# A change to a kernel

A Trainium2 kernel in raw Bass. Each change is traced through the code before it is run; then its result is given, and at the end why.

## The inputs

From the reference program:

~~~python
kernel_name = 'mk_xattn_ffn_d2_seqx_r4_2d2a1c'
~~~

The reference program's inputs, by name, type and shape:

~~~text
x: float32 [8, 256, 256]
ctx_1024: float32 [8, 256, 256]
L0_xattn_igate_w: float32 [8, 768]
L0_xattn_igate_b: float32 [8]
L0_xattn_fgate_w: float32 [8, 768]
L0_xattn_fgate_b: float32 [8]
L0_xattn_norm_w: float32 [256]
L0_ffn_Wg: float32 [256, 32]
L0_ffn_W1: float32 [32, 256, 128]
L0_ffn_W2: float32 [32, 128, 256]
L0_ffn_W3: float32 [32, 256, 128]
L0_ffn_Ws1: float32 [256, 256]
L0_ffn_Ws2: float32 [256, 256]
L0_ffn_Ws3: float32 [256, 256]
L1_xattn_pe: float32 [512, 64]
L1_xattn_W_in: float32 [256, 256]
L1_xattn_b_in: float32 [256]
L1_xattn_g_ln: float32 [256]
L1_xattn_beta_ln: float32 [256]
L1_xattn_Wp1: float32 [64, 320]
L1_xattn_bp1: float32 [320]
L1_xattn_Wp2: float32 [320, 256]
L1_xattn_bp2: float32 [256]
L1_xattn_a: float32 [1]
L1_xattn_g1: float32 [256]
L1_xattn_be1: float32 [256]
L1_xattn_W1a: float32 [256, 512]
L1_xattn_b1a: float32 [512]
L1_xattn_W1b: float32 [512, 256]
L1_xattn_b1b: float32 [256]
L1_xattn_g2: float32 [256]
L1_xattn_be2: float32 [256]
L1_xattn_W2a: float32 [256, 512]
L1_xattn_b2a: float32 [512]
L1_xattn_W2b: float32 [512, 256]
L1_xattn_b2b: float32 [256]
L1_ffn_w_router: float32 [256, 8]
L1_ffn_w_gating: float32 [256, 8]
L1_ffn_w_gate: float32 [8, 256, 1024]
L1_ffn_w_up: float32 [8, 256, 1024]
L1_ffn_w_down: float32 [8, 1024, 256]
~~~

## The kernel

This version passes the check below. Parts that the changes do not touch are left out, as marked.

~~~python
import concourse.bass as bass
from concourse import mybir
from contextlib import ExitStack
F32 = mybir.dt.float32
F32R = mybir.dt.float32r
BF16 = mybir.dt.bfloat16
U32 = mybir.dt.uint32
I32 = mybir.dt.int32
ALU = mybir.AluOpType
ACT = mybir.ActivationFunctionType
AXX = mybir.AxisListType.X
P = 128
B, SEQ, D = 8, 256, 256
NT = B * SEQ // P
NH, DH = 8, 32
E0, TOPK = 32, 4
CAP = 4 * (B * SEQ * TOPK) // E0
E1 = 8
NF = 192
STACKS = 4
# ... lines 21 to 23 left out
UW = 3 * BLK
# ... lines 25 to 29 left out
TILES = B * SEQ * TOPK // P + E0
PAIRS = TILES // 2
EW = 3 * D
RING = 6
SLOT = (3, 4, 5, 0, 1, 2)
FAR = float(1 << 20)
# ... lines 36 to 44 left out
def build(nc, dram, out_d):
    ctx = ExitStack()
    with ctx:
# ... lines 48 to 50 left out
        start, end = {}, {}
        def at(name, shape, dt=F32, off=None):
            n = 2 if dt == BF16 else 4
            for s in shape[1:]:
                n *= s
            n = (n + 63) // 64 * 64
            if off is None:
                off = top[0]
                top[0] += n
            start[name], end[name] = off, off + n
            return nc.alloc_sbuf_tensor_at(name, shape, dt, offset=off)
        x = at("x", [P, NT, D])
        dcw = at("dcw", [P, NT, D])
        ya = at("ya", [P, NT, D])
        xn = at("xn", [P, NT, D])
        xTH = at("xTH", [P, 2, NT * P], F32R)
# ... lines 67 to 96 left out
        tilen = at("tilen", [P, TILES])
# ... lines 98 to 114 left out
        wg1H, wg1L = wg1HL[:, 0, :, :], wg1HL[:, 1, :, :]
        vext = at("vext", [P, NT, NH, DH + 2])
        maskT = at("maskT", [P, 384], BF16)
        idb = at("idb", [P, P], BF16)
        gbias = at("gbias", [P, 1])
        aT = at("aT", [P, 2, 64])
        eE = at("eE", [P, 2, 64])
        den2 = at("den2", [P, 2, NH, 2])
        mean = at("mean", [P, 2, 2, NH])
        var = at("var", [P, B, 2, NH])
        rstd = at("rstd", [P, B, 2, NH])
        alog = at("alog", [P, 1])
        ea = at("ea", [P, 1])
        nl = at("nl", [P, 4])
        wnd = at("wnd", [P, 4])
        eS = at("eS", [P, 3, EW])
        assert top[0] - base <= ARENA, top[0] - base
# ... lines 132 to 137 stand in the diff
        gateW = at("gateW", [P, 4, B, P], F32, start["wH"])
        cx = at("cx", [P, NT, D], F32, end["gateW"])
        Dm = at("Dm", [P, 2, 384], F32, end["cx"])
        Cm = at("Cm", [P, 3, 384], F32, end["Dm"])
        gwt = at("gwt", [P, 6, 16], F32, start["Cm"])
        rg = at("rg", [P, 256], F32, start["sc0"])
        r1 = at("r1", [P, 256], F32, end["rg"])
        r2 = at("r2", [P, 256], F32, end["r1"])
        r3 = at("r3", [P, 256], F32, end["r2"])
        rF = at("rF", [P, 256], F32, end["r3"])
        rM = at("rM", [P, 256], F32, end["rF"])
        AE = at("AE", [P, 256], F32, end["rM"])
        ones = at("ones", [P, 256], F32, end["AE"])
        MHL = at("MHL", [P, 384], F32R, end["ones"])
        id2 = at("id2", [P, 64], F32R, end["MHL"])
        hC = at("hC", [P, B, 512], F32, start["xn"])
        xnA = at("xnA", [P, 4, D], F32, start["xn"])
# ... lines 155 to 157 left out
        fH = at("fH", [P, 2, 2, BLK], F32R, start["eS"])
# ... lines 159 to 169 left out
        assert end["fH"] <= end["eS"] and end["fL0"] <= end["xn"] and end["u8"] <= end["sc2"] and end["oT"] <= end["tri"]
        eHL = at("eHL", [P, RING, 2, EW], F32R, start["wS"])
        assert end["eHL"] <= end["wL"]
        eFlat = eHL[:, :, :, :].rearrange("p r a c -> p (r a c)")
        xl = at("xl", [P, 4, 2, D], F32, start["ya"])
# ... lines 175 to 183 left out
        lgT = at("lgT", [E0, NT * P], F32, start["vext"] + 4 * 4 * D)
        yg = at("yg", [P, 4, TOPK, D], F32, start["vext"])
        assert end["yg"] <= end["vext"] and end["lgT"] <= end["vext"]
# ... lines 187 to 191 left out
        FW = at("FW", [P, 4, 4, P], F32, start["wH"] + 4 * UW)
        ut = at("ut", [P, 2, 2, NH], F32, start["tF"])
        one = at("one", [2, P], F32R, end["ut"])
        zHL = at("zHL", [2, D], F32R, start["eS"] + 4 * 8 * D)
        kc = at("kc", [P, 5], F32, end["one"])
        FZ = at("FZ", [P, 6, P], F32, end["kc"])
        tc = at("tc", [P, 16], F32, end["FZ"])
        ended = at("ended", [P, E0], F32, end["tc"])
        sixths = at("sixths", [P, 5], F32, end["ended"])
        Win = at("Win", [P, 2, D], F32, end["FW"])
        peT = at("peT", [64, 512], F32, end["Win"])
        Wp1 = at("Wp1", [64, 320], F32, end["peT"])
        Wp2 = at("Wp2", [P, 3, D], F32, end["Wp1"])
        h1T = at("h1T", [P, 3, 512], F32, end["Wp2"])
        wf = at("wf", [P, 4, D], F32, start["vext"])
        hQ = at("hQ", [P, 2, 512], F32, start["h1T"] + 4096)
        WF = at("WF", [P, 8, D], F32, start["eS"])
        WG = at("WG", [P, 8, D], F32, start["hF"])
        tv = at("tv", [P, 4, 512], F32, start["vext"])
        PR = at("PR", [P, 512], F32, end["tv"])
        PI = at("PI", [P, 512], F32, end["PR"])
# ... lines 213 to 219 stand in the diff
            return ctx.enter_context(nc.semaphore(name))
        ident_loaded = sem("ident_loaded")
        gw_loaded = sem("gw_loaded")
        x_loaded = [sem("x0_loaded"), sem("x1_loaded")]
        ctx_loaded = sem("ctx_loaded")
        const_loaded = sem("const_loaded")
        conv_loaded = sem("conv_loaded")
        first_loaded = sem("first_loaded")
        inverse_loaded = sem("inverse_loaded")
        filter_moved = sem("filter_moved")
        stage_loaded = [sem("stage0_loaded"), sem("stage1_loaded")]
        out_stored = sem("out_stored")
        norm_done = sem("norm_done")
        dve_step = sem("dve_step")
        pool_step = sem("pool_step")
        act_step = sem("act_step")
        gatew_done = sem("gatew_done")
        id2_done = sem("id2_done")
        vext_done = sem("vext_done")
        mixT_done = sem("mixT_done")
        mixT_copied = sem("mixT_copied")
        gates_done = sem("gates_done")
# ... lines 242 to 246 left out
        rows_done = sem("rows_done")
        rowsT_done = sem("rowsT_done")
        rowsT_copied = sem("rowsT_copied")
        k_high = sem("k_high")
        k_low = sem("k_low")
        q_high = sem("q_high")
        q_low = sem("q_low")
        k_stored = [sem(f"k{g}_stored") for g in range(4)]
        q_stored = [sem(f"q{g}_stored") for g in range(4)]
        stack_loaded = [sem(f"stack{i}_loaded") for i in range(STACKS)]
        qk_done = sem("qk_done")
# ... lines 258 to 311 left out
        kp_d = nc.dram_tensor("k_parts", (2, P, 2, NT * P), F32, kind="Internal").ap()
        qp_d = nc.dram_tensor("q_parts", (2, P, 2, NT * P), F32, kind="Internal").ap()
# ... lines 314 to 318 left out
        zero_done = sem("zero_done")
# ... lines 320 to 341 left out
        up_done = sem("up_done")
        silu_done = sem("silu_done")
        mul_done = sem("mul_done")
        h_high = sem("h_high")
        shared_low = sem("shared_low")
        h_low = sem("h_low")
        down_done = sem("down_done")
        evac_done = sem("evac_done")
        block = ctx.enter_context(nc.Block())
        def wait(eng, s, value):
            if not (isinstance(value, int) and value <= 0):
                eng.wait_ge(s, value)
        def wait_low(eng, value):
            if not isinstance(value, int) or value > U8:
                eng.wait_ge(h_low, value - U8)
            elif value > 0:
                eng.wait_ge(shared_low, value)
# ... lines 359 to 364 stand in the diff
        def slot_rows(n):
            i = n % YG
            return yg[:, i, :, :] if i < 4 else ya[:, 4 * i - 8:4 * i - 4, :]
        def blocks(t, slot, plain):
            v = t[:, slot, :].rearrange("p (a c) -> p a c", c=BLK)
            return v[:, 0:3:2, :] if plain else v
        @block.sync
        def _(sp):
            xv = dram["x"].rearrange("b (h p) d -> p (b h) d", p=P)
            cv = dram["ctx"].rearrange("b (h p) d -> p (b h) d", p=P)
            sp.dma_start(ident[:, :], dram["ident"]).then_inc(ident_loaded, 16)
            sp.dma_start(cx[:, :, :], cv).then_inc(ctx_loaded, 16)
            for i in range(2):
                sp.dma_start(x[:, 8 * i:8 * i + 8, :], xv[:, 8 * i:8 * i + 8, :]).then_inc(x_loaded[i], 16)
            sp.dma_start(bcv[:, :, :], dram["bcv"]).then_inc(const_loaded, 16)
            def load(u, slot, src, plain=False):
                wait(sp, w_low, u - 1)
                sp.dma_start(blocks(wS, slot, plain), src.rearrange("p (a c) -> p a c", c=BLK)).then_inc(stage_loaded[slot], 16)
            def store_parts(to, g, signal):
                for i in range(2):
                    sp.dma_start(to[i, :, :, g * 512:(g + 1) * 512], f32(parts[:, i, :, g * 512:(g + 1) * 512])).then_inc(signal, 16)
            def load_stack(j):
                b, c = j // 2, j % 2
                if j >= STACKS:
                    sp.wait_ge(qk_done, 4 * (j - STACKS + 1))
                sp.wait_ge(k_stored[b // 2], 32)
                sp.wait_ge(q_stored[b // 2], 32)
                for a, (of, order) in enumerate(((kp_d, (0, 1, 0)), (qp_d, (0, 0, 1)))):
# ... lines 393 to 417 stand in the diff
            sp.dma_start(sS[:, :], dram["w0"][0]).then_inc(stage_loaded[0], 16)
            sp.wait_ge(zeros_stored, 16 * (TILES * D // UW))
            sp.wait_ge(filter_moved, 1)
            sp.wait_ge(up_done, 8)
            for i in range(2):
                sp.dma_start(rawA[:, i, :, :], dram["wab"][i].rearrange("p (a c) -> p a c", c=BLK)).then_inc(first_loaded, 16)
            for e in range(E0):
                wait(sp, ew_ready, e - 2)
                sp.dma_start(eS[:, e % 3, :], dram["wr"][e]).then_inc(estage_loaded[e % 3], 16)
            sp.wait_ge(tile_done, TILES + 1)
            for i in range(2):
                sp.dma_start(blocks(wS, 1 - i, True), dram["wab"][2 + i].rearrange("p (a c) -> p a c", c=BLK)).then_inc(stage_loaded[1 - i], 16)
            sp.wait_ge(bias_moved, 1)
            with sp.Fori(0, N_L1 // 2) as it:
                load(it * 2 + U_L1, 1, dram["w1"][bass.ds(it * 2, 1)].rearrange("a p c -> (a p) c"))
                load(it * 2 + U_L1 + 1, 0, dram["w1"][bass.ds(it * 2 + 1, 1)].rearrange("a p c -> (a p) c"))
            ov = out_d.rearrange("b (h p) d -> p (b h) d", p=P)
            for g in range(4):
                sp.wait_ge(evac_done, 4 * (M_L1 + 4 * N_L1) - 16 + 4 * (g + 1))
                sp.dma_start(ov[:, 4 * g:4 * g + 4, :], x[:, 4 * g:4 * g + 4, :]).then_inc(out_stored, 16)
            sp.wait_ge(out_stored, 64)
        @block.vector
        def _(dve):
            steps = [0]
            def link(ins):
                steps[0] += 1
                ins.then_inc(dve_step, 1)
                dve.wait_ge(dve_step, steps[0])
            def statistics(src, g):
                for n in range(4 * g, 4 * g + 4):
                    last = dve.bn_stats(st[:, n, :], src[:, n, :])
# ... lines 449 to 456 left out
            def spreads(src, groups):
                for g in groups:
                    statistics(src, g)
# ... lines 460 to 471 left out
            for k, v in enumerate((-0.5, 1.0 / DH, EPS, 1e-6, -1.0)):
                dve.memset(kc[:, k:k + 1], v)
            link(dve.memset(ones[:, :], 1.0))
            dve.tensor_copy(one[:, :], ones[0:2, 0:P]).then_inc(ones_set, 1)
            dve.wait_ge(ones_set, 1)
            dve.memset(vext[:, :, :, DH:DH + 1], 1.0)
            dve.wait_ge(ctx_loaded, 16)
            link(dve.tensor_copy(vext[:, :, :, 0:DH], cx[:, :, :].rearrange("p n (h d) -> p n h d", h=NH)))
            for i in range(2):
                dve.wait_ge(x_loaded[i], 16)
                for g in (2 * i, 2 * i + 1):
                    statistics(x, g)
            for n in range(NT):
                last = dve.bn_aggr(mv[:, n, :], st[:, n, :])
            link(last)
            widen(range(4))
# ... lines 488 to 503 stand in the diff
            link(dve.scalar_tensor_tensor(r1[64:, :], rg[64:, :], 0.0, r3[64:, :], ALU.min, ALU.subtract))
            dve.tensor_tensor_scan(rF[64:, :], ones[64:, :], r1[64:, :], 0.0, ALU.mult, ALU.add).then_inc(logf_done, 1)
            dve.wait_ge(logf_moved, 1)
            link(dve.tensor_tensor(AE[0:64, :], rg[0:64, :], rF[0:64, :], ALU.subtract))
            link(dve.tensor_tensor_scan(rM[0:64, :], AE[0:64, :], AE[0:64, :], -3.0e38, ALU.max, ALU.max))
            link(dve.tensor_tensor(r3[0:64, :], rF[0:64, :], rM[0:64, :], ALU.add))
            dve.tensor_scalar(AE[64:, :], r3[0:64, :], -1.0, None, ALU.mult)
            link(dve.tensor_scalar(r1[0:64, :], rM[0:64, :], -1.0, None, ALU.mult))
            link(dve.tensor_copy(MHL[0:64, P:], r1[0:64, :]))
            link(dve.tensor_tensor(r2[0:64, :], r1[0:64, :], f32(MHL[0:64, P:]), ALU.subtract))
            dve.tensor_copy(MHL[0:64, 0:P], r1[0:64, P:])
            dve.tensor_copy(MHL[64:, 0:P], r2[0:64, P:])
            dve.tensor_copy(MHL[64:, P:], r2[0:64, :]).then_inc(rows_done, 1)
            def split_gates():
                dve.wait_ge(const_loaded, 11 * 16)
                link(dve.tensor_copy(wg0H[:, :, :], wg0[:, :, :]))
                link(dve.tensor_tensor(wg0L[:, :, :], wg0[:, :, :], f32(wg0H[:, :, :]), ALU.subtract))
                link(dve.tensor_copy(wg1H[:, :, :], wg1[:, :, :]))
                dve.tensor_tensor(wg1L[:, :, :], wg1[:, :, :], f32(wg1H[:, :, :]), ALU.subtract).then_inc(gate_split, 1)
                low = cmp8[0:2, :, :].rearrange("p e j -> p (e j)")
                link(dve.tensor_copy(zHL[:, :], bcv[0:2, 3, :]))
                link(dve.tensor_tensor(low, bcv[0:2, 3, :], f32(zHL[:, :]), ALU.subtract))
# ... lines 526 to 534 stand in the diff
                    c = c.unsqueeze(len(c.shape))
                return c.to_broadcast(shape)
            den = den2[:, :, :, 0]
            def head_work(b, part):
                o = ps[:, 4 + 2 * (b % 2):6 + 2 * (b % 2), 0:NH * (DH + 2)].rearrange("p s (h d) -> p s h d", h=NH)
                if part == 0:
                    dve.wait_ge(pv_done, 8 * (b + 1))
                    link(dve.tensor_copy(den2[:, :, :, :], o[:, :, :, DH:DH + 2]))
                    dve.tensor_tensor(hC[:, b, :].rearrange("p (s h d) -> p s h d", s=2, h=NH), o[:, :, :, 0:DH],
                                      den2[:, :, :, 1].unsqueeze(3).to_broadcast([P, 2, NH, DH]), ALU.subtract).then_inc(head_read, 1)
                if part == 1:
                    link(dve.scalar_tensor_tensor(den, den, -1.0, den, ALU.mult, ALU.max))
                    link(dve.tensor_tensor(den, den, eE[:, :, 8 * b:8 * b + 8], ALU.max))
                    link(dve.tensor_scalar(den, den, 1e-6, DEN_MAX, ALU.add, ALU.min))
                    link(dve.scalar_tensor_tensor(mean[:, b % 2, :, :], den, EPS, den, ALU.mult, ALU.mult))
                if part == 2:
                    dve.wait_ge(head_squared, b + 1)
                    q = hQ[:, b % 2, :].rearrange("p (s h d) -> p s h d", s=2, h=NH)
                    link(dve.tensor_reduce(var[:, b, :, :], q, AXX, ALU.add))
                    dve.tensor_tensor(var[:, b, :, :], var[:, b, :, :], mean[:, b % 2, :, :], ALU.add).then_inc(head_var, 1)
            def filter_rows():
                dve.wait_ge(window_done, 2)
                dve.wait_ge(pos2_done, 1)
                p2 = ps[:, 6:8, :].rearrange("p a (c d) -> p (a c) d", d=D)
                link(dve.tensor_tensor(wf[:, :, :], p2, bcv[:, 6:7, :].to_broadcast([P, 4, D]), ALU.add))
                for k in range(4):
                    last = dve.tensor_scalar(wf[:, k, :], wf[:, k, :], wnd[:, k:k + 1], None, ALU.mult)
                last.then_inc(filt_done, 1)
            for i in range(B * NH):
                dve.wait_ge(qk_done, i + 1)
                dve.wait_ge(decay_done, i + 1)
                wait(dve, pv_done, i - 2)
# ... lines 567 to 572 stand in the diff
                    head_work(b - 2, 2)
                if b in (4, 6) and i % 8 in (5, 6, 7):
                    first = 2 * (b - 4)
                    dve.wait_ge(head_added, b - 2)
                    if i % 8 < 7:
                        for n in range(first + 2 * (i % 8 - 5), first + 2 * (i % 8 - 4)):
                            last = dve.bn_stats(st[:, n, :], x[:, n, :])
                    else:
                        for n in range(first, first + 4):
                            last = dve.bn_aggr(mv[:, n, :], st[:, n, :])
                    link(last)
            def turned_high_low(g):
                for c in range(2):
                    j = 2 * g + c
                    dve.wait_ge(xT_copied, j + 1)
                    dve.tensor_tensor(xTM[:, c, g * 512:(g + 1) * 512], ps[:, TURNED[j % 4], :], f32(xTH[:, c, g * 512:(g + 1) * 512]),
                                      ALU.subtract).then_inc(xT_low, 1)
# ... lines 590 to 593 left out
            pair = hC[:, B - 2:B, :].rearrange("p b (g d) -> p (b g) d", d=DH)
# ... lines 595 to 601 left out
            link(dve.tensor_tensor(pair, pair, y.rearrange("p b s h -> p (b s h)").unsqueeze(2).to_broadcast([P, 4 * NH, DH]), ALU.mult))
# ... lines 603 to 638 left out
            link(dve.tensor_scalar(cmp8[:, 0, :], tilen[:, 0:8], float(P), None, ALU.mult))
# ... lines 640 to 642 left out
            link(dve.tensor_reduce(m1, lg, AXX, ALU.max))
            dve.tensor_tensor(sc0[:, :, :], lg, bc(m1, E0), ALU.subtract).then_inc(shifted_done, 1)
# ... lines 645 to 662 left out
            link(dve.tensor_reduce(rt[:, 0, :], ps[:, 3, :].rearrange("p (n e) -> p e n", n=NT), AXX, ALU.add))
            link(dve.tensor_scalar(rt[:, 0, :], rt[:, 0, :], float(CAP), None, ALU.min))
            link(dve.tensor_tensor(cmp8[:, :, :], rt[:, 0, :].unsqueeze(2).to_broadcast([P, E0, 8]), cmp8[:, :, :], ALU.is_gt))
            link(dve.tensor_reduce(rt[:, 1, :], cmp8[:, :, :], AXX, ALU.add))
            link(dve.tensor_tensor_scan(rt[:, 2, :], rt[:, 3, :], rt[:, 1, :], 0.0, ALU.mult, ALU.add))
            link(dve.tensor_tensor(rt[:, 3, :], rt[:, 2, :], rt[:, 1, :], ALU.subtract))
            link(dve.tensor_scalar(rt[:, 3, :], rt[:, 3, :], float(P), None, ALU.mult))
            dve.wait_ge(counts_done, 2)
            ranks = ps[:, 4, :].rearrange("p (n e) -> p n e", n=NT)
            link(dve.tensor_scalar(sc3[:, :, :], ranks, float(CAP), FAR, ALU.is_ge, ALU.mult))
# ... lines 673 to 675 left out
            for k in range(TOPK):
# ... lines 677 to 679 left out
                link(dve.tensor_reduce(slk[:, :, k], sc1[:, :, :], AXX, ALU.add))
# ... lines 681 to 684 left out
            link(dve.tensor_reduce(m1, sc0[:, :, :], AXX, ALU.add))
# ... lines 686 to 688 left out
            def table_columns():
                e, slot, t = (tc[0:TILES, k:k + 1] for k in (1, 2, 3))
                link(dve.tensor_scalar(ended[0:TILES, :], rt[0:TILES, 2, :], tc[0:TILES, 0:1], None, ALU.is_le))
                link(dve.tensor_reduce(e, ended[0:TILES, :], AXX, ALU.add))
                link(dve.tensor_scalar(e, e, float(E0 - 1), None, ALU.min))
                link(dve.tensor_scalar(sixths[0:TILES, :], tc[0:TILES, 4:9], e, None, ALU.is_le))
                link(dve.tensor_reduce(t, sixths[0:TILES, :], AXX, ALU.add))
                link(dve.scalar_tensor_tensor(slot, t, -float(RING), e, ALU.mult, ALU.add))
                link(dve.tensor_scalar(t, slot, 3.0, -6.0, ALU.is_ge, ALU.mult))
                link(dve.tensor_tensor(slot, slot, t, ALU.add))
                dve.tensor_scalar(slot, slot, 3.0, float(2 * EW // 256), ALU.add, ALU.mult).then_inc(cols_done, 1)
# ... lines 700 to 739 left out
            for i in range(8):
                step(i, i % 2, 0)
                dve.wait_ge(h_high, i + 1)
                dve.tensor_tensor(hL[:, i % 2, :], hF[:, i % 2, :], f32(hH[:, i % 2, :]), ALU.subtract).then_inc(shared_low, 1)
# ... lines 744 to 757 left out
            for n in range(6):
# ... lines 759 to 761 left out
                def w(first, step):
                    return WG[:, 2 * first + fh:8:2 * step, :].unsqueeze(2).to_broadcast([P, 4 // step, 2, D])
# ... lines 764 to 766 left out
                link(dve.tensor_tensor(tv[:, 0::2, :], tv[:, 0::2, :], tv[:, 1::2, :], ALU.subtract))
# ... lines 768 to 774 left out
            def tile_low(q, b):
                dve.wait_ge(tT_high, q + 1)
                wait(dve, tU_done, q - 1)
                dve.tensor_tensor(hL[:, b, :], ps[:, b, :], f32(hH[:, b, :]), ALU.subtract).then_inc(tT_low, 1)
# ... lines 779 to 783 left out
            def hidden_low(q, b):
                dve.wait_ge(tH_high, q + 1)
                wait(dve, tile_done, pairs_done(q - 1))
                dve.tensor_tensor(rhL[:, b, :, :], ps[:, 4 + b, 0:D].rearrange("p (t c) -> p t c", t=2), f32(rhH[:, b, :, :]),
                                  ALU.subtract).then_inc(tH_low, 1)
# ... lines 789 to 796 left out
            def body(it, first=False, last=False):
                for j in range(4):
# ... lines 799 to 804 left out
                    if not (first and j == 0):
                        ring = (j + 3) % 4
                        filled = it if j else it - 1
                        tile_out(q - 1, (j + 1) % 2, ring, None if first or (isinstance(filled, int) and filled < 1) else filled * 16)
            body(0, first=True)
# ... lines 810 to 839 left out
            def spread(kind, g):
                if kind == "A":
                    dve.wait_ge(combined, 4 * g + 4)
                statistics(ya if kind == "B" else x, g)
# ... lines 844 to 870 left out
            def turned_low(kind, g, only=(0, 1), bank=2):
                for c in only:
                    dve.wait_ge(xT_copied, 8 + 2 * turn(kind, g) + c + 1)
                    dve.tensor_tensor(xTL[:, c, g * 512:(g + 1) * 512], ps[:, bank + c, :], f32(xTH[:, c, g * 512:(g + 1) * 512]),
                                      ALU.subtract).then_inc(xT_low, 1)
            def ffn_low(kind, g, c):
                n = FIRST + 4 * BLOCKS.index((kind, g)) + c
                dve.wait_ge(silu_done, n + 1)
                dve.tensor_tensor(hL[:, n % 2, :], hF[:, n % 2, :], f32(hH[:, n % 2, :]), ALU.subtract).then_inc(h_low, 1)
            def block_out(kind, g):
# ... lines 881 to 884 left out
                for t in range(4):
                    n = 4 * g + t
                    acc = ps[:, 4 + 2 * (pos % 2) + t // 2, (t % 2) * D:(t % 2 + 1) * D]
                    if kind == "A":
                        dve.scalar_tensor_tensor(ya[:, n, :], x[:, n, :], scl[:, 0, n:n + 1], acc, ALU.mult, ALU.add).then_inc(evac_done, 1)
# ... lines 890 to 892 left out
            def gated(g):
                for n in range(4 * g, 4 * g + 4):
                    dve.scalar_tensor_tensor(ya[:, n, :], ya[:, n, :], ofs[:, 0, n:n + 1], dcw[:, n, :], ALU.add, ALU.mult).then_inc(block_added, 1)
                dve.wait_ge(block_added, 4 * g + 4)
            def weight_low(kind, i):
# ... lines 898 to 900 left out
                for k in range(2):
                    c = slice(k * D, (k + 1) * D)
                    dve.scalar_tensor_tensor(low[:, 0, c], raw[:, 0, c], cols[:, gain + k:gain + k + 1], f32(high[:, 0, c]), ALU.mult, ALU.subtract)
                dve.tensor_tensor(low[:, 1, :], raw[:, 1, :], f32(high[:, 1, :]), ALU.subtract).then_inc(w_low, 1)
            def router_shift(bank, first, count, order):
                r = slice(first, first + count)
# ... lines 907 to 913 left out
                link(dve.tensor_reduce(sm[:, r, :], s1v, AXX, ALU.max))
                link(dve.tensor_tensor(s1v, s1v, sm[:, r, :].unsqueeze(3).to_broadcast([P, count, 2, E1]), ALU.subtract))
                dve.tensor_scalar(s1v[:, :, 1, :], s1v[:, :, 1, :], 10.0, None, ALU.mult).then_inc(shifted_done, 1)
            def router_weights(first, count, order):
                r = slice(first, first + count)
# ... lines 919 to 921 left out
                link(dve.tensor_reduce(sm[:, r, :], s1v, AXX, ALU.add))
# ... lines 923 to 925 left out
                link(dve.tensor_reduce(sm2[:, r], s2, AXX, ALU.add))
# ... lines 927 to 933 left out
            link(dve.tensor_tensor(bh[:, :, :], bcv[:, 0:2, :], f32(bf[:, :, :]), ALU.subtract))
# ... lines 935 to 1049 left out
            def expert_low(it, local):
                n, b = it * 16 + (8 * U_L1 + local), local % 2
                dve.wait_ge(h_high, n + 1 - PLAIN)
                dve.tensor_tensor(hL[:, b, :], hF[:, b, :], f32(hH[:, b, :]), ALU.subtract).then_inc(h_low, 1)
# ... lines 1054 to 1062 left out
            def body(it, first=False):
                for local in range(16):
# ... lines 1065 to 1067 left out
                    elif not first:
                        mixed(it - 1, (local + 13) // 2, (local + 13) % 2)
                    expert_low(it, local)
                    if first and local == 0:
                        router_shift(5, 8, 4, 2)
                        turned_low("L", 3, bank=6)
                    if first and local == 1:
                        router_shift(6, 12, 4, 3)
                    if first and local == 2:
                        router_weights(8, 8, 2)
            body(0, first=True)
# ... lines 1079 to 1083 left out
        def _(act):
            act.dma_start(gwt[:, :, :], dram["gw"]).then_inc(gw_loaded, 16)
            for t, n in ((gbias, "gbias"), (maskT, "maskT"), (cols, "cols"), (iot, "iot"), (tilen, "tilen"), (tri, "tri"), (wg0, "wg0"),
                         (wg1, "wg1"), (alog, "alog"), (nl, "nl")):
# ... lines 1088 to 1091 left out
            for j in range(8):
                mix_copy(j, kT[:, j % 2, (j // 2) * 512:(j // 2 + 1) * 512])
            act.wait_ge(mixT_copied, 8)
            for j in range(8):
                cols_ = slice((j // 2) * 512, (j // 2 + 1) * 512)
                act.activation(parts[:, 0, j % 2, cols_], kT[:, j % 2, cols_], ACT.Identity).then_inc(k_high, 1)
            for j in range(8):
                mix_copy(8 + j, qT[:, j % 2, (j // 2) * 512:(j // 2 + 1) * 512])
            act.wait_ge(const_loaded, 11 * 16)
            act.activation(ea[:, :], gbias[:, :], ACT.Exp)
            act.wait_ge(gates_done, 1)
# ... lines 1103 to 1115 left out
            def square(b):
                act.wait_ge(head_read, b + 1)
                wait(act, head_var, b - 1)
                act.activation(hQ[:, b % 2, :], hC[:, b, :], ACT.Square, scale=float(DH) ** -0.5).then_inc(head_squared, 1)
            def normalise_rows(g):
                act.wait_ge(rows_scaled, g // 2 + 1)
                for n in range(4 * g, 4 * g + 4):
                    act.activation(xn[:, n, :], x[:, n, :], ACT.Identity, scale=rs[:, n:n + 1], bias=sd[:, n:n + 1]).then_inc(rows_normed, 1)
            def turned_rows(g):
                for c in range(2):
                    j = 2 * g + c
                    act.wait_ge(xT_done, j + 1)
                    act.activation(xTH[:, c, g * 512:(g + 1) * 512], ps[:, TURNED[j % 4], :], ACT.Identity).then_inc(xT_copied, 1)
# ... lines 1129 to 1153 left out
            act.activation(wnd[:, :], nl[:, :], ACT.Exp, scale=ea[:, :]).then_inc(window_done, 1)
# ... lines 1155 to 1243 left out
            def body(it, first=False, last=False, loads=4):
                for j in range(4):
# ... lines 1246 to 1253 left out
                    if not (first and j < 2):
                        store_pair(q - 2, (j + 2) % 4)
            body(0, first=True)
# ... lines 1257 to 1262 left out
            def normalise(kind, g):
                src, dst = {"A": (x, xnA), "B": (ya, xnB), "L": (x, xnL)}[kind]
# ... lines 1265 to 1268 left out
                for t in range(4):
                    n = 4 * g + t
                    act.activation(dst[:, t, :], src[:, n, :], ACT.Identity, scale=scl[:, j, n:n + 1],
                                   bias=ofs[:, j, n:n + 1]).then_inc(normed[kind], 1)
            def turned(kind, g, only=(0, 1), bank=2):
                i = TURNS.index((kind, g))
                for c in only:
                    act.wait_ge(xT_done, 8 + 2 * i + c + 1)
                    act.activation(xTH[:, c, g * 512:(g + 1) * 512], ps[:, bank + c, :], ACT.Identity).then_inc(xT_copied, 1)
# ... lines 1278 to 1299 left out
            def exponentials(first, count, shifts):
                s1 = sc0[:, first:first + count, 0:16]
# ... lines 1302 to 1367 left out
                if local == 10 and not last:
                    split_high(it * 2 + (U_L1 + 2), 1, it * 16 + 16 * (U_L1 // 2 + 1))
            for local in range(16):
                expert_silu(0, local, False)
                if local == 1:
                    turned("L", 3, bank=6)
                if local == 3:
                    exponentials(8, 8, 3)
            with act.Fori(1, N_L1 // 2 - 1) as it:
                for local in range(16):
                    expert_silu(it, local, False)
            for local in range(16):
                expert_silu(N_L1 // 2 - 1, local, True)
        @block.gpsimd
        def _(pool):
            steps = [0]
            def link(ins):
# ... lines 1385 to 1391 stand in the diff
            pool.tensor_tensor(id2[:, :], ident[:, 0:64], ident[:, 64:128], ALU.add).then_inc(id2_done, 1)
            link(pool.memset(gateW[:, :, :, :], 0.0))
            pool.wait_ge(gw_loaded, 16)
            link(pool.tensor_tensor(gwt[:, 2:4, :], gwt[:, 2:4, :], gwt[:, 4:6, :], ALU.add))
            for b in range(B):
# ... lines 1397 to 1411 stand in the diff
                hc = hC[:, b, :].rearrange("p (g d) -> p g d", d=DH)
                pool.wait_ge(head_var, b + 1)
                v = var[:, b, :, :].rearrange("p s h -> p (s h)")
                link(pool.tensor_tensor(rstd[:, b, :, :].rearrange("p s h -> p (s h)"), v, kc[:, 0:1].to_broadcast([P, 2 * NH]), ALU.pow))
                link(pool.tensor_tensor(hc, hc, rows_of(rstd[:, b, :, :]), ALU.mult))
                h2 = hC[:, b, :].rearrange("p (s d) -> p s d", s=2)
                link(pool.tensor_tensor(h2, h2, bcv[:, 2:3, :].to_broadcast([P, 2, D]), ALU.mult))
                pool.tensor_tensor(x[:, 2 * b:2 * b + 2, :], x[:, 2 * b:2 * b + 2, :], h2, ALU.add).then_inc(head_added, 1)
                pool.wait_ge(head_added, b + 1)
            for b in range(B - 2):
                finish(b)
            def split_low(u, slot, plain=False):
                pool.wait_ge(w_high, u + 1)
                pool.tensor_tensor(blocks(wL, slot, plain), blocks(wS, slot, plain), f32(blocks(wH, slot, plain)),
                                   ALU.subtract).then_inc(w_low, 1)
            def low(n, b):
                pool.wait_ge(h_high, n + 1)
                pool.tensor_tensor(hL[:, b, :], hF[:, b, :], f32(hH[:, b, :]), ALU.subtract).then_inc(h_low, 1)
            def split_expert(e):
                high, low_ = eHL[:, SLOT[e % RING], 0, :], eHL[:, SLOT[e % RING], 1, :]
                if e >= RING:
                    pool.wait_ge(tile_done, pool.value_load(ptab[0:1, e - RING:e - RING + 1], min_val=1, max_val=TILES + 1))
                pool.wait_ge(estage_loaded[e % 3], e // 3 * 16 + 16)
                pool.tensor_tensor(high, eS[:, e % 3, :], zcol[:, :].to_broadcast([P, EW]), ALU.add).then_inc(ew_high, 1)
                pool.wait_ge(ew_high, e + 1)
                pool.tensor_tensor(low_, eS[:, e % 3, :], f32(high), ALU.subtract).then_inc(ew_ready, 1)
            pool.wait_ge(probs_done, 1)
            pool.wait_ge(w_high, 1)
            pool.tensor_tensor(sL[:, :], sS[:, :], f32(sH[:, :]), ALU.subtract).then_inc(w_low, 1)
            pool.wait_ge(zeros_stored, 16 * (TILES * D // UW))
            def scatter(count):
                for _ in range(count):
# ... lines 1444 to 1446 left out
                    pool.indirect_dma_start(xs_d, bass.IndirectOffsetOnAxis(ap=idS[:, n, k:k + 1], axis=0), xn[:, n, :], None,
# ... lines 1448 to 1480 left out
            def add_residual(g):
                pool.wait_ge(scaled["B"], g + 1)
                t = x[:, 4 * g:4 * g + 4, :]
                pool.tensor_tensor(t, t, ya[:, 4 * g:4 * g + 4, :], ALU.add).then_inc(residual_added, 1)
# ... lines 1485 to 1498 left out
        def _(pe):
# ... lines 1500 to 1502 left out
            def mix_turned(src, j):
                g, c = j % 8 // 2, j % 2
                wait(pe, mixT_copied, j - 3)
                for t in range(4):
                    last = pe.transpose(ps[:, j % 4, t * P:(t + 1) * P], src[:, 4 * g + t, c * P:(c + 1) * P], ident[:, :])
                last.then_inc(mixT_done, 1)
            def gates(src, b, first):
                for k in range(2):
                    last = pe.matmul(ps[:, 4, 0:SEQ], gateW[:, first + k, b, :], src[:, k, b * SEQ:(b + 1) * SEQ],
                                     start=first == 2 and b == 0 and k == 0, stop=first == 0 and b == B - 1 and k == 1, skip_group_check=True)
# ... lines 1513 to 1519 left out
            for b in range(B):
                gates(kT, b, 2)
            for g in range(5):
                if g < 4:
                    pe.wait_ge(norm_done, 4 * g + 4)
                    mix_turned(xn, 8 + 2 * g)
                    mix_turned(xn, 9 + 2 * g)
                if g > 0:
                    pe.wait_ge(mixT_copied, 8 + 2 * g)
                    gates(qT, 2 * g - 2, 0)
                    last = gates(qT, 2 * g - 1, 0)
            last.then_inc(gates_done, 1)
# ... lines 1532 to 1534 left out
            pe.wait_ge(rows_done, 1)
# ... lines 1536 to 1539 left out
            pe.wait_ge(vext_done, 1)
            pe.wait_ge(rowsT_copied, 1)
            def scores(i):
                j = i // 4
                k, q = (stack(j)[0:3 * DH, a, i % 4, :] for a in range(2))
                wait(pe, mixed_done, i - 1)
                if i % 4 == 0:
                    pe.wait_ge(stack_loaded[j % STACKS], 96 * (j // STACKS + 1))
                pe.matmul(ps[:, i % 2, P:384], k[:, 0:P], q, start=True, stop=True)
                pe.matmul(ps[:, i % 2, 0:P], k[:, P:], q[:, P:], start=True, stop=True).then_inc(qk_done, 1)
                wait(pe, decay_done, i - 1)
                spare(2 + i % 2, 2)
                pe.matmul(ps[:, 2 + i % 2, 0:256], idb[:, :], maskT[:, 0:256], start=True, stop=False, skip_group_check=True)
                pe.matmul(ps[:, 2 + i % 2, 0:384], id2[:, i:i + 1].to_broadcast([P, P]), MHL[:, :], start=False, stop=True,
                          skip_group_check=True).then_inc(arg_done, 1)
            def values(i):
                b, h = i // NH, i % NH
# ... lines 1557 to 1562 stand in the diff
                pe.matmul(o1, Cm[:, i % 3, 0:P], vext[:, 2 * b + 1, h, :], start=False, stop=True).then_inc(pv_done, 1)
            for i in range(B * NH):
                scores(i)
                if i >= 2:
                    values(i - 2)
            values(B * NH - 2)
            values(B * NH - 1)
            def turn_rows(g):
                pe.wait_ge(rows_normed, 4 * g + 4)
                pe.wait_ge(head_read, B - 1)
                for c in range(2):
                    j = 2 * g + c
                    wait(pe, xT_low, j - 3)
                    for t in range(4):
                        last = pe.transpose(ps[:, TURNED[j % 4], t * P:(t + 1) * P], xn[:, 4 * g + t, c * P:(c + 1) * P], ident[:, :])
                    last.then_inc(xT_done, 1)
            def logits_turned(g):
# ... lines 1580 to 1583 left out
                for k in range(2):
                    for a, w in ((xTH, wg0H), (xTM, wg0H), (xTH, wg0L)):
# ... lines 1586 to 1593 left out
            def filter_part(lt):
                first = 256 * (lt % 2) + lt // 2
                for k in range(3):
                    rows = P if k < 2 else 64
                    last = pe.matmul(ps[:, 6 + lt // 2, (lt % 2) * D:(lt % 2 + 1) * D], h1T[0:rows, k, first:first + 255:2],
                                     Wp2[0:rows, k, :], start=k == 0, stop=k == 2)
                return last
            def context_part(b):
# ... lines 1602 to 1607 left out
                for r in range(2):
                    for k in range(2):
                        last = pe.matmul(ps[:, bank, r * D:(r + 1) * D], kT[:, k, b * SEQ + r:(b + 1) * SEQ:2], Win[:, k, :],
# ... lines 1611 to 1645 left out
            for e in range(2):
                for f in range(4):
                    for k in range(2):
                        last = pe.matmul(ps[:, 6 * e + f // 2, (f % 2) * D:(f % 2 + 1) * D], FW[:, 2 * e + k, f, :],
# ... lines 1650 to 1664 left out
            def up(n, local, u, slot, muls):
# ... lines 1666 to 1671 left out
                for half in range(2 if muls is not None else 1):
                    q = 0
                    for k in range(2):
                        col = half * BLK + k * D + c * P
                        for w, s, v in ((wH, sH, xTH), (wL, sL, xTH), (wH, sH, xTM if slot is None else xTL)):
# ... lines 1677 to 1722 left out
            def inverse(n):
                qs = BLOCKS6[n]
                pe.wait_ge(prod_dve, n + 1)
                for j, q in enumerate(qs):
# ... lines 1727 to 1730 left out
                    for h in range(2):
                        for ri, src in enumerate((PR, PI)):
                            last = pe.matmul(ps[:, 4 + 2 * (q % 2) + h, :], GI[rows, 2 * ri + fh, h * P:(h + 1) * P], src[rows, :],
# ... lines 1734 to 1757 left out
            def place(v):
                return (v & 0x1F00).with_bounds(min_val=0, max_val=2 * EW * (RING - 1))
# ... lines 1760 to 1813 left out
            def turn(kind, g, idle=0, bank=2):
                i = TURNS.index((kind, g))
                src = {"A": xnA, "B": xnB, "L": xnL}[kind]
# ... lines 1817 to 1819 left out
                for c in range(2):
                    for t in range(4):
                        last = pe.transpose(ps[:, bank + c, t * P:(t + 1) * P], src[:, t, c * P:(c + 1) * P], ident[:, :])
                    last.then_inc(xT_done, 1)
            def ffn_up(kind, g, c):
# ... lines 1825 to 1830 left out
                for k in range(2):
# ... lines 1832 to 1836 left out
                    for w, v in ((high, xTH), (low, xTH), (high, xTL)):
# ... lines 1838 to 1870 left out
            def router_logits(bank, first, count):
                pe.wait_ge(xT_low, 8 + 2 * TURNS.index(("L", (first + count) // 4 - 1)) + 2)
                for n in range(first, first + count):
                    o = ps[:, bank, (n - first) * 32:(n - first) * 32 + 32]
                    for k in range(2):
                        pe.matmul(o, xTH[:, k, n * P:(n + 1) * P], wg1HL[:, :, k, :], start=k == 0, stop=False, skip_group_check=True)
# ... lines 1877 to 1955 left out
def constants(np):
# ... lines 1957 to 1978 left out
    nl = -np.stack([2 * p, 2 * (p + P), 2 * p + 1, 2 * (p + P) + 1], 1)
    f = np.float32
    return {"ident": np.eye(P).astype(f), "fz": fz.astype(f), "fw": fw.astype(f), "gi": gfull.astype(f),
            "maskT": mask, "tri": tri, "nl": nl.astype(f), "iot": np.tile(np.arange(E0), (P, 1)).astype(f),
            "tilen": np.tile(np.arange(TILES), (P, 1)).astype(f)}
def kernel(**inputs):
# ... lines 1985 to 1989 left out
    I = {k: np.asarray(v) for k, v in inputs.items()}
# ... lines 1991 to 2029 left out
    out = nc.dram_tensor("out_0", (B, SEQ, D), F32, kind="ExternalOutput").ap()
# ... lines 2031 to 2033 left out
~~~

## The check

Each version is built for the chip and then run in the instruction-level simulator with its race detector on. The run must end, and the outputs must be finite and agree with the reference within bounds. A version can fail by a data race, a semaphore race, a deadlock, NaN or inf, wrong values, a read of memory that it has not written, or a refusal by the build. The simulator fills memory that was never written with NaN and refuses most reads of bytes that still belong to an earlier tile. The race detector takes semaphore waits and drains, with what follows from them, as order. Queue order serves between TensorE's matmuls and transposes, except in the row-tile case below; on another engine it does not order a compute instruction's write after an earlier compute instruction's read, whatever the distance. It also counts as data races, when nothing orders them, two engines on one PSUM bank and 32-partition quadrant, reads included; two matmuls from different row tiles of one tiling mode into one bank and quadrant; and two Pool instructions in which different Q7 cores both read or both write the same 16 partitions, the cores being counted from each operand's start partition. A wait on an engine's compute instruction covers its earlier compute instructions. Most reads of SBUF or PSUM bytes last written under another tensor's name are refused, padding included.

## Change 1, to the kernel above

~~~diff
--- before.py
+++ after.py
@@ -132,6 +132,8 @@
         parts = at("parts", [P, 2, 2, NT * P], F32R, start["dcw"])
         stackA = at("stackA", [P, 2, 2, 4, SEQ], F32R, start["wS"])
         stackB = at("stackB", [P, 2, 2, 4, SEQ], F32R, start["xTH"])
+        stackC = at("stackC", [P, 2, 4, SEQ], F32R, start["xn"] + 4 * 8 * D)
+        stackD = at("stackD", [P, 2, 4, SEQ], F32R, start["eS"])
         qT = at("qT", [P, 2, NT * P], F32, start["xTH"])
         kT = at("kT", [P, 2, NT * P], F32, start["xTL"])
         xTM = at("xTM", [P, 2, NT * P], F32R, start["ya"])
@@ -213,7 +215,7 @@
         GI = at("GI", [P, 4, D], F32, end["PI"])
         assert end["sixths"] <= end["tF"] and end["Zs"] <= start["FW"] and end["sL"] <= start["FW"] and end["WG"] <= end["hH"] and end["sS"] <= end["hL"]
         assert end["Cm"] <= start["tF"] and end["kc"] <= end["tF"] and end["h1T"] <= start["Dm"] and end["id2"] <= end["cw2"]
-        assert end["parts"] <= end["ya"] and end["stackA"] <= start["FW"] and end["stackB"] <= end["xTH"]
+        assert end["parts"] <= end["ya"] and end["stackA"] <= start["FW"] and end["stackB"] <= end["xTH"] and end["stackC"] <= end["xn"] and end["stackD"] <= end["eS"]
         assert end["hC"] <= end["xn"] and end["hQ"] <= start["Dm"] and end["GI"] <= end["vext"] and end["WF"] <= end["eS"]
         ps = ctx.enter_context(nc.psum_tensor("ps", [P, 8, 512], F32))
         def sem(name):
@@ -359,6 +361,8 @@
         def pairs_done(k):
             return 0 if isinstance(k, int) and k <= 0 else k * 2 + 1
         def stack(j):
+            if j in (2, 3):
+                return (stackC, stackD)[j - 2][:, :, :, :]
             return (stackA, stackB)[j % STACKS // 2][:, j % 2, :, :, :]
         def f32(ap):
             return ap.bitcast(F32)
@@ -393,25 +397,34 @@
                     for r, i in enumerate(order):
                         src = of[i, :, c, b * SEQ:(b + 1) * SEQ].rearrange("(h d) t -> d h t", d=DH)
                         sp.dma_start(f32(stack(j)[r * DH:(r + 1) * DH, a, :, :]), src).then_inc(stack_loaded[j % STACKS], 16)
-            for g in range(4):
+            sp.wait_ge(k_low, 2)
+            store_parts(kp_d, 0, k_stored[0])
+            sp.wait_ge(q_low, 2)
+            store_parts(qp_d, 0, q_stored[0])
+            load_stack(0)
+            load_stack(1)
+            sp.wait_ge(gates_done, 1)
+            load_stack(2)
+            load_stack(3)
+            for g in range(1, 4):
                 sp.wait_ge(k_low, 2 * g + 2)
                 store_parts(kp_d, g, k_stored[g])
-            for g in range(4):
+            for g in range(1, 4):
                 sp.wait_ge(q_low, 2 * g + 2)
                 store_parts(qp_d, g, q_stored[g])
-                if g == 0:
-                    load_stack(0)
-            sp.wait_ge(gates_done, 1)
-            for j in range(1, STACKS):
-                load_stack(j)
-            sp.wait_ge(vext_done, 1)
+                if g == 1:
+                    load_stack(4)
+                    load_stack(5)
+            load_stack(6)
+            load_stack(7)
+            sp.wait_ge(vext_done, 4)
             for t, n in ((FZ, "fz"), (FW, "fw"), (Win, "win"), (peT, "pet"), (Wp1, "wp1"), (Wp2, "wp2")):
                 sp.dma_start(t[tuple(slice(None) for _ in t.shape)], dram[n]).then_inc(conv_loaded, 16)
             sp.wait_ge(zero_done, 1)
             zv = xs_d.rearrange("(a p c) d -> a p (c d)", p=P, c=UW // D)
             for a in range(TILES * D // UW):
-                if STACKS + a < 2 * B:
-                    load_stack(STACKS + a)
+                if 2 * STACKS + a < 2 * B:
+                    load_stack(2 * STACKS + a)
                 sp.dma_start(zv[a], eS[:, 0:2, :].rearrange("p i c -> p (i c)")).then_inc(zeros_stored, 16)
             sp.wait_ge(pv_done, B * NH)
             sp.dma_start(GI[:, :, :], dram["gi"]).then_inc(inverse_loaded, 16)
@@ -488,16 +501,23 @@
             link(row_scales(range(4)))
             for n in range(NT):
                 dve.tensor_scalar(xn[:, n, :], x[:, n, :], mv[:, n, 0:1], rs[:, n:n + 1], ALU.subtract, ALU.mult).then_inc(norm_done, 1)
-            for g in range(4):
-                last = dve.tensor_reduce(vext[:, 4 * g:4 * g + 4, :, DH + 1], vext[:, 4 * g:4 * g + 4, :, 0:DH], AXX, ALU.add)
-                if g == 3:
-                    link(last)
-                    dve.tensor_scalar(vext[:, :, :, DH + 1], vext[:, :, :, DH + 1], 1.0 / DH, None, ALU.mult).then_inc(vext_done, 1)
+            def query_high(g):
                 dve.wait_ge(k_stored[g], 32)
                 for c in range(2):
                     cols_ = slice(g * 512, (g + 1) * 512)
                     dve.wait_ge(mixT_copied, 8 + 2 * g + c + 1)
                     dve.tensor_copy(parts[:, 0, c, cols_], qT[:, c, cols_]).then_inc(q_high, 1)
+            def head_means(g):
+                means = vext[:, 4 * g:4 * g + 4, :, DH + 1]
+                link(dve.tensor_reduce(means, vext[:, 4 * g:4 * g + 4, :, 0:DH], AXX, ALU.add))
+                dve.tensor_scalar(means, means, 1.0 / DH, None, ALU.mult).then_inc(vext_done, 1)
+            head_means(0)
+            query_high(0)
+            for c in range(2):
+                dve.wait_ge(q_high, c + 1)
+                dve.tensor_tensor(parts[:, 1, c, 0:512], qT[:, c, 0:512], f32(parts[:, 0, c, 0:512]), ALU.subtract).then_inc(q_low, 1)
+            for g in range(1, 4):
+                head_means(g)
             dve.wait_ge(gates_copied, 1)
             dve.scalar_tensor_tensor(r1[64:, :], rg[64:, :], -1.0, rg[64:, :], ALU.mult, ALU.min).then_inc(negabs_done, 1)
             dve.wait_ge(softplus_done, 2)
@@ -526,9 +546,6 @@
                 link(dve.tensor_scalar(low, low, ident[0:2, 1:2], None, ALU.mult))
                 dve.scalar_tensor_tensor(zHL[:, :], f32(zHL[:, :]), ident[0:2, 0:1], low, ALU.mult, ALU.add).then_inc(bias_split, 1)
                 dve.wait_ge(bias_split, 1)
-            split_gates()
-            dve.tensor_scalar(tc[:, 0:1], nl[:, 0:1], -0.5, None, ALU.mult)
-            link(dve.tensor_scalar(tc[:, 4:9], tilen[:, 0:5], float(RING), float(RING), ALU.mult, ALU.add))
             def constant(k, shape):
                 c = kc[:, k:k + 1]
                 while len(c.shape) < len(shape):
@@ -567,6 +584,13 @@
                 dve.scalar_tensor_tensor(Cm[:, i % 3, :], ps[:, i % 2, 0:384], float(DH) ** -0.5, Dm[:, i % 2, :],
                                          ALU.mult, ALU.mult).then_inc(mixed_done, 1)
                 b = i // NH
+                if 5 <= i < 8:
+                    query_high(i - 4)
+                if i == 14:
+                    split_gates()
+                if i == 15:
+                    dve.tensor_scalar(tc[:, 0:1], nl[:, 0:1], -0.5, None, ALU.mult)
+                    link(dve.tensor_scalar(tc[:, 4:9], tilen[:, 0:5], float(RING), float(RING), ALU.mult, ALU.add))
                 if i >= 8 and i % 8 in (2, 3):
                     head_work(b - 1, i % 8 - 2)
                 if i >= 16 and i % 8 == 1:
@@ -1385,7 +1409,6 @@
                 steps[0] += 1
                 ins.then_inc(pool_step, 1)
                 pool.wait_ge(pool_step, steps[0])
-            pool.memset(eS[:, 0:2, :], 0.0).then_inc(zero_done, 1)
             link(pool.memset(zcol[:, :], 0.0))
             pool.wait_ge(ident_loaded, 16)
             pool.tensor_copy(idb[:, :], ident[:, :])
@@ -1397,15 +1420,19 @@
                 for a in range(2):
                     last = pool.tensor_copy(gateW[:, :, b, 64 * a + 8 * b:64 * a + 8 * b + 8], gwt[:, 0:4, 8 * a:8 * a + 8])
             last.then_inc(gatew_done, 1)
-            def low_parts(src, first, signal):
-                for j in range(8):
+            def low_parts(src, copied, first, last, signal):
+                for j in range(2 * first, 2 * last):
                     g, c = j // 2, j % 2
                     cols_ = slice(g * 512, (g + 1) * 512)
-                    pool.wait_ge(q_high if first else k_high, j + 1)
+                    pool.wait_ge(copied, j + 1)
                     pool.tensor_tensor(parts[:, 1, c, cols_], src[:, c, cols_], f32(parts[:, 0, c, cols_]), ALU.subtract).then_inc(signal, 1)
-            low_parts(kT, 0, k_low)
-            low_parts(qT, 8, q_low)
+            low_parts(kT, k_high, 0, 1, k_low)
             pool.wait_ge(const_loaded, 11 * 16)
+            pool.wait_ge(rows_done, 1)
+            low_parts(kT, k_high, 1, 4, k_low)
+            low_parts(qT, q_high, 1, 4, q_low)
+            pool.wait_ge(qk_done, 16)
+            pool.memset(eS[:, 0:2, :], 0.0).then_inc(zero_done, 1)
             def rows_of(ap):
                 return ap.rearrange("p s h -> p (s h)").unsqueeze(2).to_broadcast([P, 2 * NH, DH])
             def finish(b):
@@ -1557,6 +1584,7 @@
                 o0, o1 = (ps[:, 4 + 2 * (b % 2) + s, h * (DH + 2):(h + 1) * (DH + 2)] for s in range(2))
                 pe.wait_ge(mixed_done, i + 1)
                 if h == 0:
+                    pe.wait_ge(vext_done, b // 2 + 1)
                     wait(pe, head_read, b - 1)
                 pe.matmul(o0, Cm[:, i % 3, P:2 * P], vext[:, 2 * b, h, :], start=True, stop=True)
                 pe.matmul(o1, Cm[:, i % 3, 2 * P:3 * P], vext[:, 2 * b, h, :], start=True, stop=False)
~~~

### Trace

**Step 1. Hunks in order.**
- Layout: adds `stackC` (8192 B at `xn`+8192) and `stackD` (8192 B at `eS`), with end asserts.
- `stack(j)`: j = 2, 3 now use the new buffers. All others keep `stackA`/`stackB`.
- Sync: stores k0 and q0, loads stacks 0 and 1, waits `gates_done`, then loads 2 and 3. Stores 1..3 and loads 4..7 follow, then the wait `vext_done` 4. The zero loop now loads from stack 8.
- Vector: `head_means(g)` gives four `vext_done` increments. `query_high(0)` and low part 0 run early; `query_high(1..3)` run at i = 5..7. `split_gates` and the `tc` setup move to i = 14, 15.
- Pool: the `eS` memset moves behind `qk_done` 16. `low_parts` is split around `rows_done`.
- PE: `values` adds the wait `vext_done` ≥ b//2+1.

**Step 2. Sizes.** `xn` is 16·256·4 = 16384 B. `stackC` is 2·4·256·4 = 8192 B and ends exactly at `end["xn"]`. `eS` is 3·768·4 = 9216 B, and `stackD` covers its first 8192. `zHL` begins at `eS`+8192, so it is disjoint from `stackD`.

**Step 3. Does the new `stackC` collide with `xn` or `hC`?** Stack 2 loads after `gates_done`. That increment sits on the last gates matmul, behind every PE transpose of `xn`, and those were gated on `norm_done` up to 16, so the Vector writes are covered too. `hC[:, 4, :]` is the first `hC` block inside `stackC`. It is written at i = 42, after `qk_done` 43, while stack 2 is read by scores 8..11. Both sides are ordered.

**Step 4. `stackD` against the memset.** Stack 3 is read by scores 12..15. `pool.wait_ge(qk_done, 16)` precedes `pool.memset(eS[:, 0:2, :], 0.0)`. Scores 12 had waited for `stack_loaded[3]` = 96, which puts the DMA writes before the memset as well. The zero stores wait for `zero_done`.

**Step 5. Does `q_low`, now incremented by two engines, race?** Vector makes increments 1 and 2. Pool makes 3..8 only after `pool.wait_ge(rows_done, 1)`, and `rows_done` is a later Vector instruction. Sync's wait for 2 therefore can only be met by Vector's two. Waits for 4, 6 and 8 count Pool's ordered increments.

**Step 6. Is there a cycle?** The first segment needs `k_low` 2 (Pool, before `rows_done`), then `k_stored[0]` 32, `query_high(0)`, `q_low` 2 and `q_stored[0]`. None of these needs a later event. Pool then waits for `rows_done`, which rests on the gates. `k_low` 4..8 lets Sync store k1..k3. `query_high(1)` at i = 5 waits for `k_stored[1]`, and Vector needs `qk_done` 6, served by stacks 0 and 1. At i = 7 `qk_done` 8 is still served by those. PE may run ahead into stack 2, already issued. Pool's q low 3..8 follow `q_high` 3..8. Sync at g = 1 waits `q_low` 4, then loads 4 (`qk_done` 4) and 5 (`qk_done` 8). Vector's i = 8..15 needs stacks 2 and 3 only. No cycle shows.

**Step 7. Slot reuse.** j = 4 replaces stack 0 after `qk_done` 4. j = 6 goes into `stackB`, which lies over `qT`. Sync has by then passed `q_low` 8 at g = 3, and q lows follow q highs; PE's `qT` reads are covered by `gates_done`. j = 8 replaces stack 4 after `qk_done` 4·(8−4+1) = 20, after scores 16..19. j = 15 waits for 48; stack 11 is scores 44..47. The zero source has 2·768 = 1536 elements, which must equal `UW`, so BLK = 512 and the loop has 96·256/1536 = 16 trips. Trips 0..7 load stacks 8..15, so every stack is loaded.

**Step 8. What bytes does stack 1 cover, now that it loads before `gates_done`?** The removed lines loaded only stack 0 before `sp.wait_ge(gates_done, 1)`; stack 1 came after it. `stackA` starts at `start["wS"]` and is 2·2·4·256·4 = 16384 B. `stack(1)` is bytes 8192..16384 of it, with a = 0 at 8192..12288 and a = 1 at 12288..16384.

`wS` has two slots of UW = 1536 floats, 12288 B in all. The a = 1 half therefore lies wholly beyond `wS`. The allocation lines of `wS`, `wH` and `wL` are left out, but printed asserts bound them. `end["stackA"] <= start["FW"]`, with `FW` at `start["wH"] + 4 * UW` = `wH`+6144, puts `wH` at or after `wS`+10240, hence behind `wS`. `eHL` at `wS` is 6·2·768·4 = 36864 B and must end by `end["wL"]`. That is exactly three buffers of 12288 B in the order `wS`, `wH`, `wL`. So `wH` starts at `wS`+12288, short of an unseen buffer between them.

`gateW` is placed at `start["wH"]`, and `gateW[:, 0, :, :]` is 8·128·4 = 4096 B: `wS`+12288..16384. This is exactly the a = 1 half of stack 1, on partitions 0..95.

**Step 9. Is anything ordering that DMA after PE's reads of `gateW[:, 0]`?** PE reads it in `gates(qT, b, 0)` with k = 0, for b = 0..7. The last pair, b = 6 and 7, comes at g = 4 behind `pe.wait_ge(mixT_copied, 16)`, and only then is `gates_done` incremented.

Sync reaches `load_stack(1)` after `k_stored[0]` 32 and `q_stored[0]` 32. `q_stored[0]` rests on `q_low` 2, thus on `query_high(0)`, which waits for `mixT_copied` 8+0+1+1 = 10. Nothing in that chain implies `mixT_copied` 16 or any qT gate matmul. j = 1 < STACKS, so no `qk_done` wait applies. The order is open: the DMA writes q-part rows while PE may still read gate weights. The Trainium skill (DMA page) says that the issuing sequencer does the waiting and DMA engines wait on no semaphore; no later wait can hold these writes back. The old stack 1 had this closed by `gates_done`.

**Step 10. Remaining places.** `head_means` links the reduce before the scale, and `values` waits for its group g = b//2. `sp.wait_ge(vext_done, 4)` precedes the loads over `cx`. `split_gates` at i = 14 writes `zHL` beyond `stackD`. Its other destinations' placement is left out.

**Step 11. Forecast.** One fault stands out: `load_stack(1)` before `gates_done` writes over `gateW[:, 0]` with PE's reads unordered. Corrupted gate weights could also give wrong values, but the missing order itself is what the race detector should report first. The residual doubt is the unseen placement of `wH`, which the asserts nearly fix.

Verdict before the run: it fails with a data race (chance of passing: 8 in 100).

### Result

The version failed with a data race.

~~~text
RaceCondition: Single-core race (core 0)
WRITE(stackA_118) without proper synchronization with prior op READ(gateW_125) which is PE instruction #65, but this WRITE is only synchronized with PE instructions through #56. The current op is SDMA packets on HWDGE queue of SP (qSPDynamicHW) engines 0,1,2,3,4,5,6,7,8,9,10,11,12,13,14,15 (#18 on engine 0).
Prior Instruction I-5665 :  PE Matmult wait:S[mixT_copied]>=10 out=[dt.float32@ps_set+2048:[[4096, 128], [1, 256]]] in=[dt.float32@qT_122_set:[[4096, 128], [1, 256]], dt.float32@gateW_125_set:[[4096, 128], [1, 128]]] start_tensor_calc=False stop_tensor_calc=False tile_size=(128, 128) tile_position=(0, 0) 
Current Instruction I-224 :  SP DMACopy out=[dt.float32@stackA_118_set+3072:[[4096, 32], [256, 4], [1, 256]]] in=[dt.float32@q_parts_set+2048:[[4096, 32], [131072, 4], [1, 256]]] queue=qSPDynamicHW mode=Copy oob_is_err=True cce_op=AluOpType.bypass single_packet=False ant_dge_precooked=True  update:S[stack1_loaded]+=16
~~~

## Trying a fix

Steps 8 and 9 found it: element 3072 of `stackA` is byte 12288, stack 1's a = 1 half over `gateW[:, 0]`. PE read #65 lies beyond the covered #56. The wait for `gates_done` must precede `load_stack(1)`; stack 0 stays below `gateW`.

~~~diff
--- before.py
+++ after.py
@@ -403,6 +403,6 @@
             store_parts(qp_d, 0, q_stored[0])
             load_stack(0)
+            sp.wait_ge(gates_done, 1)
             load_stack(1)
-            sp.wait_ge(gates_done, 1)
             load_stack(2)
             load_stack(3)
~~~

`gates_done` sits on the last matmul that reads `gateW`, so every write of stack 1 then follows those reads. No cycle arises: Sync already waited there before stacks 2 and 3, and the gates need no stack. Semaphore counts and space stay the same. The remaining risk is a second fault behind the first, likely around the moved `split_gates` or the later `eS` memset, where users stand in left-out lines. Chance of passing: 85 in 100.

The patched version passed the check.

The run confirms that `load_stack(1)` behind `sp.wait_ge(gates_done, 1)` removes the race, and that the rest of the change passes with it; the patched version was not run on a chip. The patch cures the fault. It gives up only the early issue of stack 1, while `load_stack(0)` stays ahead of the gates. That stack 0 lies below `gateW` does not need the exact place of `wH`: stack 0 ends at `wS`+8192, and the printed `FW` bound, with `UW` = 1536, puts `wH` at `wS`+10240 or later.

## Why change 1 failed

The deciding rule, from the Trainium skill's DMA page: semaphore waits happen on the issuing sequencer before dispatch, so Sync has to wait, directly or through a chain of waits, for PE's last read of `gateW[:, 0]` before it issues the load. Before the change, the loop `for j in range(1, STACKS)` stood behind `sp.wait_ge(gates_done, 1)` and gave that order. A chip would be exposed too: query data could replace gate weights still in use, depending on timing (not run).

The trace in hindsight. Step 9 decided it, with the overlap from step 8. Step 8 rested on the left-out placement of `wH`, inferred from the asserts as `wS`+12288, although the printed `FW` bound alone only puts it at 10240 or later; the message confirms the overlap, though not the exact byte. The trace named no second fault, and the patched version, which keeps the rest of the change, passed the check. Step 10 left the other destinations of `split_gates` open for want of lines; the checker reported nothing there in the patched version.

To carry over. When a DMA load moves ahead of a wait in a layout of overlaid buffers, compute the bytes of that particular slice and find every engine or DMA that may still read or write those bytes under another name; the load has to be ordered after each of them. A neighbouring slice that was safe that early proves nothing for the next one.
